# Linear attention followed by two top-2 mixture-of-experts layers with layer norms

A Trainium2 kernel in raw Bass, and a series of changes to it. Each change is traced through the code, then its result is given.

The kernel runs its phases one after another: `attention_phase`, `routing_phase`, `expert_phase` with Gelu experts, `between_phase` (normalisation and a second routing), `expert_phase` with gated Silu experts, and `final_phase`. Routing leaves slot-to-row indices in `IDX`. Each expert phase walks 40 units of 256 slots: the pool gathers rows, PE transposes and multiplies, ACT applies the activation and the gate, DVE splits operands into high and low parts, and the pool adds the results into `acc_dram` by indirect DMA. Buffers such as `xg`, `mg`, `gate` and `ysb` have one copy each and are reused by every unit. Hand-written semaphores order the engines; several are seeded before the first unit, so each wait's threshold has to count the seed.

## The inputs

The reference program's inputs, by name, type and shape:

~~~text
L0_attn_x: float32 [2, 2048, 256]
L0_attn_norm1_scale: float32 [256]
L0_attn_norm2_scale: float32 [256]
L0_attn_Wq: float32 [256, 256]
L0_attn_bq: float32 [256]
L0_attn_Wk: float32 [256, 256]
L0_attn_bk: float32 [256]
L0_attn_Wv: float32 [256, 256]
L0_attn_bv: float32 [256]
L0_attn_Wg: float32 [256, 256]
L0_attn_bg: float32 [256]
L0_attn_Wo: float32 [256, 256]
L0_attn_bo: float32 [256]
L0_attn_router_W: float32 [256, 8]
L0_attn_router_b: float32 [8]
L0_attn_W1: float32 [8, 256, 1024]
L0_attn_b1: float32 [8, 1024]
L0_attn_W2: float32 [8, 1024, 256]
L0_attn_b2: float32 [8, 256]
L0_ffn_ln_gamma: float32 [256]
L0_ffn_ln_beta: float32 [256]
L0_ffn_router_w: float32 [8, 256]
L0_ffn_w12: float32 [8, 2048, 256]
L0_ffn_w3: float32 [8, 256, 1024]
~~~

## The kernel

This version passes the check below. Parts that the changes do not touch are left out, as marked.

~~~python
from contextlib import ExitStack
import numpy as np
import concourse.bass as bass
from concourse import mybir
F32 = mybir.dt.float32
F32R = mybir.dt.float32r
BF16 = mybir.dt.bfloat16
I32 = mybir.dt.int32
ALU = mybir.AluOpType
ACT = mybir.ActivationFunctionType
AX_X = mybir.AxisListType.X
P = 128
BATCH, SEQ, D = 2, 2048, 256
N = BATCH * SEQ
NT = N // P
TPB = NT // BATCH
KD = D // P
H, DK = 16, 16
HALF = DK // 2
CHUNK = 64
E = 8
HPH = P // DK
SW = P + HPH
HID = 1024
NF = HID // P
CAP = 1280
SLOTS = E * CAP
TILES_E = CAP // P
UW = 256
UPE = CAP // UW
UNITS = E * UPE
UT = UW // P
SC = E * TILES_E
EPS = 1e-5
CLAMP = 10000.0
ROWS = N + 2 * P
WCHUNK = 344
C_ID, C_TRI, C_MASK = 0, P, 2 * P
C_IOTA = C_MASK + SW
C_REV = C_IOTA + P
C_TOK = C_REV + E
C_DIF = C_TOK + NT
C_DUMP = C_DIF + P
C_SEG = C_DUMP + SC
C_META = C_SEG + E * NT
C_EPS = C_META + 4
C_N = C_EPS + 2
# ... lines 48 to 69 left out
def by_partition(dram):
    return dram[0:N].rearrange("(p t) d -> p t d", t=NT)
def after(eng, sem, count, passed=None):
    if isinstance(count, int) and count <= 0:
        return
    eng.wait_ge(sem, count)
    if passed is not None:
        eng.sem_inc(passed, 1)
LEAD = 3
LAG = 2
LOOP_FROM = 4
LOOP_STEPS = (NT - LOOP_FROM - LEAD) // 2
# ... lines 82 to 98 left out
def attention_phase(nc, bank, passed, io, X, cst, small, wraw, ws0):
    used = []
    with ExitStack() as ctx:
        def sb(name, shape, dt=F32):
            return ctx.enter_context(nc.sbuf_tensor("A_" + name, shape, dt))
        def sem(name):
            used.append(nc.alloc_semaphore(name="A_" + name))
            return used[-1]
# ... lines 107 to 153 left out
        LATER = 6
# ... lines 155 to 213 left out
        def _(pool):
            nc.gpsimd.memset(mhalf[:, :], -0.5).then_inc(s_cst, 1)
            nc.gpsimd.memset(zeros[:, :], 0.0).then_inc(s_cst, 1)
            nc.gpsimd.memset(va[:, :, :, :], 1.0).then_inc(s_cst, 1)
            nc.gpsimd.memset(wraw[:, 4 * HID:LOOP_STEPS * WCHUNK], 0.0).then_inc(s_wz, 1)
            pool.wait_ge(s_cst, 3)
            pool.wait_ge(xg[0], 32)
            def step(at):
                if (t := at(-2)) is not None:
                    after(pool, s_ssq2, t.n + 1, s_pass)
                    after(pool, s_xn, t.n - 1, s_pass)
                    nc.gpsimd.tensor_tensor(r2[:, t.b:t.b + 1], ssq2[:, t.b:t.b + 1], mhalf[:, :], ALU.pow).then_inc(s_r2, 1)
                if (t := at(-1)) is not None:
                    after(pool, s_g, t.n + 1, s_pass)
                    after(pool, s_on, t.n + 1, s_pass)
                    after(pool, s_to, t.n - 1, s_pass)
                    nc.gpsimd.tensor_tensor(og[:, t.b, :], on[:, t.b, :], gt[:, t.b, :], ALU.mult).then_inc(s_og, 1)
                if (t := at(1)) is not None:
                    if isinstance(t.n, int) and t.n == 0:
                        pool.wait_ge(loads, 16 * LATER)
                    after(pool, s_qk, t.n + 1, s_pass)
                    after(pool, s_rot, t.n, s_pass)
                    for a in range(2):
                        sn = rope[:, t.i, HALF + a * HALF:HALF + (a + 1) * HALF]
                        nc.gpsimd.tensor_tensor(halves(rb[:, :])[:, :, a, :], halves(qk[:, :])[:, :, 1 - a, :],
                                                sn.unsqueeze(1).to_broadcast([P, 2 * H, HALF]), ALU.mult).then_inc(s_rb, 1)
                if (t := at(3)) is not None:
                    after(pool, s_ssq1, t.n + 1, s_pass)
                    after(pool, s_xs, t.n - 1, s_pass)
                    nc.gpsimd.tensor_tensor(r1[:, t.b:t.b + 1], ssq1[:, t.b:t.b + 1], mhalf[:, :], ALU.pow).then_inc(s_r1, 1)
                if (t := at(-1)) is not None:
                    after(pool, s_x1, t.n - 1, s_pass)
                    nc.gpsimd.tensor_tensor(xb[:, t.b, :], X[:, t.T, :], bo[:, :], ALU.add).then_inc(s_xb, 1)
                if (t := at(-2)) is not None:
                    after(pool, s_xb, t.n + 1, s_pass)
                    after(pool, s_x1, t.n + 1, s_pass)
                    nc.gpsimd.tensor_tensor(X[:, t.T, :], X[:, t.T, :], x1[:, t.b, :], ALU.add).then_inc(s_xacc, 1)
                if (t := at(0)) is not None:
                    after(pool, s_th, t.n + 1, s_pass)
                    nc.gpsimd.tensor_scalar(gt[:, t.b, :], gt[:, t.b, :], 0.5, 0.5, ALU.mult, ALU.add).then_inc(s_g, 1)
            def all_x():
                for q in range(1, 4):
                    pool.wait_ge(xg[q], 32)
            def weight_lows(j):
                cols = bass.ds(j * WCHUNK, WCHUNK)
                after(pool, s_wsh, j + 1, s_pass)
                nc.gpsimd.tensor_tensor(ws0[:, 1, cols], wraw[:, cols], ws0[:, 0, cols].bitcast(F32), ALU.subtract).then_inc(s_wsl, 1)
            run_tiles(pool, step, all_x, weight_lows)
        @block.scalar
        def _(act):
            for k in range(KD):
                act.wait_ge(s_w, k + 1)
                nc.scalar.activation(wsp[:, 0, k, :], wqkvg[:, k, :], ACT.Copy).then_inc(s_wh, 1)
            act.wait_ge(xg[0], 32)
            def step(at):
                if (t := at(-2)) is not None:
# ... lines 270 to 295 left out
                if (t := at(0)) is not None:
                    after(act, s_vg, 2 * t.n + 2)
                    nc.scalar.activation(gt[:, t.b, :], gt[:, t.b, :], ACT.Tanh, scale=0.5).then_inc(s_th, 1)
                if (t := at(-1)) is not None:
                    after(act, s_to, t.n + 1)
# ... lines 301 to 309 left out
            def all_x():
                for q in range(1, 4):
                    act.wait_ge(xg[q], 32)
                act.wait_ge(s_wst, 16 * 5)
            def weight_highs(j):
# ... lines 315 to 318 left out
        def _(dve):
# ... lines 320 to 333 left out
            def step(at):
                if (t := at(-2)) is not None:
# ... lines 336 to 339 left out
                    after(dve, s_xn, t.n - 1)
                    nc.vector.tensor_tensor(x1[:, t.b, :], wo_ps, xb[:, t.b, :], ALU.add).then_inc(s_x1, 1)
                if (t := at(0)) is not None:
                    after(dve, s_ex, t.n + 1)
                    after(dve, s_sa, 2 * t.n - 2)
                    after(dve, s_tq, t.n - 1)
                    nc.vector.scalar_tensor_tensor(out=phi[:, t.b, :], in0=rot[:, t.b, :], scalar=0.0, in1=neg[:, t.b, :],
                                                   op0=ALU.max, op1=ALU.add).then_inc(s_phi, 1)
                if (t := at(0)) is not None:
                    after(dve, s_pj1, t.n + 1)
                    after(dve, s_sa, 2 * t.n - 2)
                    nc.vector.tensor_tensor(va[:, t.b, :, 0:P], b_p1[:, 0:D].rearrange("p (k c) -> p k c", k=KD),
                                            bqkvg[:, 2 * D:3 * D].rearrange("p (k c) -> p k c", k=KD), ALU.add).then_inc(s_vg, 1)
                if (t := at(-1)) is not None:
                    after(dve, s_num, t.n + 1)
                    nc.vector.tensor_scalar(den[:, :, :], num_ps[:, :, P:SW], 1e-6, None, ALU.add).then_inc(s_den, 1)
                    after(dve, s_den, t.n + 1)
                    after(dve, s_on, t.n)
# ... lines 358 to 367 left out
                if (t := at(0)) is not None:
                    after(dve, s_og, t.n - 1)
                    nc.vector.tensor_tensor(gt[:, t.b, :], b_p1[:, D:2 * D], bqkvg[:, 3 * D:4 * D], ALU.add).then_inc(s_vg, 1)
                if (t := at(1)) is not None:
                    after(dve, s_pj0, t.n + 1)
                    after(dve, s_rb, 2 * t.n)
                    nc.vector.tensor_tensor(qk[:, :], b_p0[:, :], bqkvg[:, 0:2 * D], ALU.add).then_inc(s_qk, 1)
                if (t := at(0)) is not None:
                    mask(t, 0)
                if (t := at(2)) is not None:
                    after(dve, s_xT, t.n + 1)
                    after(dve, s_pj1, t.n - 1)
                    nc.vector.tensor_tensor(xT[:, t.b, 1, :, :], tx_ps, xT[:, t.b, 0, :, :].bitcast(F32), ALU.subtract).then_inc(s_xl, 1)
                if (t := at(1)) is not None:
                    after(dve, s_qk, t.n + 1)
# ... lines 383 to 387 left out
                if (t := at(1)) is not None:
                    after(dve, s_rb, 2 * t.n + 2)
                    after(dve, s_ra, t.n + 1)
                    nc.vector.tensor_tensor(rot[:, t.b, :], ra[:, :], rb[:, :], ALU.add).then_inc(s_rot, 1)
                    after(dve, s_rot, t.n + 1)
                    nc.vector.tensor_scalar(neg[:, t.b, :], rot[:, t.b, :], 0.0, None, ALU.min).then_inc(s_mn, 1)
# ... lines 394 to 483 left out
DVE_PAIRS = 14
ACT_PAIRS = 2 * NT - DVE_PAIRS
class Routing:
    def __init__(self, nc, bank, ctx, io, tag, first, IDX, cst, bias):
        def sb(name, shape, dt=F32):
            return ctx.enter_context(nc.sbuf_tensor(f"{tag}_{name}", shape, dt))
        def sem(name):
            return ctx.enter_context(nc.semaphore(f"{tag}_{name}"))
# ... lines 492 to 522 left out
    def constants(self, pool):
        nc, cst = self.nc, self.cst
        nc.gpsimd.memset(self.ones[:, :], 1.0).then_inc(self.s_set, 1)
        nc.gpsimd.tensor_copy(self.tri[:, :], cst[:, C_TRI:C_TRI + P]).then_inc(self.s_set, 1)
        nc.gpsimd.tensor_scalar(self.tok2[:, :], cst[:, C_TOK:C_TOK + NT], 2.0, 0.0, ALU.mult, ALU.add).then_inc(self.s_set, 1)
    def rows(self, act):
        nc = self.nc
# ... lines 530 to 535 left out
    def store(self, sp):
        sp.wait_ge(self.s_meta, 1)
        sp.dma_start(by_partition(self.io["meta"]), self.META[:, :, :]).then_inc(self.s_ms, 16)
        sp.wait_ge(self.s_ms, 16)
    def select(self, dve):
        nc, cst = self.nc, self.cst
        V = nc.vector
# ... lines 543 to 546 left out
        def chain(ins):
            done[0] += 1
            ins.then_inc(self.s_v, 1)
            dve.wait_ge(self.s_v, done[0])
        def over_e(ap):
            return ap.unsqueeze(2).to_broadcast([P, NT, E])
        chain(V.tensor_tensor(LG[:, :, :], lg_ps, self.bias[:, :].unsqueeze(1).to_broadcast([P, NT, E]), ALU.add))
        if not self.first:
            chain(V.tensor_scalar(LG[:, :, :], LG[:, :, :], CLAMP, -CLAMP, ALU.min, ALU.max))
        for c in range(2):
# ... lines 557 to 563 left out
            if c == 0:
                chain(V.scalar_tensor_tensor(out=LG[:, :, :], in0=oh[:, 0, :, :], scalar=-3e38, in1=LG[:, :, :],
                                             op0=ALU.mult, op1=ALU.add))
        V.tensor_tensor(self.sel[:, :, :].rearrange("p e t -> p t e"), oh[:, 0, :, :], oh[:, 1, :, :], ALU.add).then_inc(self.s_sel, 1)
        dve.wait_ge(self.s_ex, 1)
        chain(V.tensor_scalar(self.den[:, :], self.ex[:, :], 1.0, 0.0 if self.first else 1e-12, ALU.add, ALU.add))
# ... lines 570 to 585 left out
        chain(V.tensor_scalar(self.pci[:, 0, :, :], self.inv[:, :, :], P - 1, None, ALU.bitwise_and))
        V.tensor_scalar(self.brow[:, :, :], self.pci[:, 0, :, :], -1.0, 0.5, ALU.mult, ALU.add).then_inc(self.s_pc, 1)
        V.tensor_copy(self.pcf[:, :, :, :], self.pci[:, :, :, :]).then_inc(self.s_pc, 1)
        dve.wait_ge(self.s_pc, 2)
# ... lines 590 to 595 left out
                            ALU.mult).then_inc(self.s_col, 1)
            if not by_act:
                V.tensor_scalar(self.row[:, n, :], self.iota, self.pcf[:, 0, c, T:T + 1], 0.5, ALU.is_ge,
                                ALU.subtract).then_inc(self.s_rowd, 1)
        V.tensor_tensor(META[:, :, 3], META[:, :, 2], self.ex[:, :], ALU.mult).then_inc(self.s_meta, 1)
        dve.wait_ge(self.s_f, 1)
        V.tensor_copy(self.steps[:, :], self.bank[2][:, 0:SC]).then_inc(self.s_fs, 1)
        v_ps = self.bank[2][:, P:P + SC]
        dve.wait_ge(self.s_f, 2)
        chain(V.scalar_tensor_tensor(out=self.free[:, :], in0=v_ps, scalar=0.0, in1=cst[:, C_DUMP:C_DUMP + SC],
                                     op0=ALU.is_equal, op1=ALU.mult))
        V.scalar_tensor_tensor(out=self.IDX[:, 0:SC], in0=v_ps, scalar=-1.0, in1=self.free[:, :], op0=ALU.add, op1=ALU.add)
    def place(self, pe):
        nc, bank = self.nc, self.bank
        pe.wait_ge(self.s_set, 2)
        pe.wait_ge(self.s_sel, 1)
        cols = self.sel[:, :, :].rearrange("p e t -> p (e t)")
        nc.tensor.matmul(bank[1][:, 0:NT * E], self.ones[:, :], cols, start=True, stop=True).then_inc(self.s_rank, 1)
        nc.tensor.matmul(bank[3][:, 0:NT * E], self.tri[:, :], cols, start=True, stop=True).then_inc(self.s_rank, 1)
        for n in range(2 * NT):
            pe.wait_ge(self.s_col, n + 1)
            if n < ACT_PAIRS:
                pe.wait_ge(self.s_row, n + 1)
            else:
                pe.wait_ge(self.s_rowd, n - ACT_PAIRS + 1)
            ins = nc.tensor.matmul(bank[2][:, 0:SC], self.row[:, n, :], self.col[:, n, :], start=(n == 0), stop=(n == 2 * NT - 1))
        ins.then_inc(self.s_f, 1)
        pe.wait_ge(self.s_fs, 1)
        nc.tensor.matmul(bank[2][:, P:P + SC], self.cst[:, C_DIF:C_DIF + P], self.steps[:, :], start=True, stop=True).then_inc(self.s_f, 1)
def routing_phase(nc, bank, io, IDX, cst, bias, used):
    with ExitStack() as ctx:
        R = Routing(nc, bank, ctx, io, "R1", True, IDX, cst, bias)
        block = ctx.enter_context(nc.Block())
        @block.sync
        def _(sp):
            R.store(sp)
        @block.gpsimd
        def _(pool):
            R.constants(pool)
            nc.clear_and_free_semaphores(used)
        @block.scalar
        def _(act):
            R.rows(act)
        @block.vector
        def _(dve):
            R.select(dve)
        @block.tensor
        def _(pe):
            R.place(pe)
def expert_phase(nc, bank, passed, io, tag, glu, IDX, scb, cst, wraw, ws):
    xn_dram, acc_dram, w_dram = (io["xn2"], io["acc2"], io["w_ffn"]) if glu else (io["xn1"], io["acc1"], io["w_moe"])
    qw = 1536 if glu else 1024
    w2_at = 4096 if glu else 2048
    with ExitStack() as ctx:
        def sb(name, shape, dt=F32):
            return ctx.enter_context(nc.sbuf_tensor(f"{tag}_{name}", shape, dt))
        def sem(name):
            return ctx.enter_context(nc.semaphore(f"{tag}_{name}"))
        xg = sb("xg", [P, UT, D])
        mg = sb("mg", [P, UT, 4])
        gm = sb("gm", [P, UT, 2])
        gate = sb("gate", [P, UT])
        xraw = sb("xraw", [P, KD, UW])
        xT = sb("xT", [P, 2, KD, UW], F32R)
        hT = sb("hT", [P, 2, NF, UW], F32R)
        hraw = sb("hraw", [P, 4, UW])
        sg = sb("sg", [P, 4, UW]) if glu else None
        yraw = None if glu else sb("yraw", [P, UT, D])
        ysb = sb("ysb", [P, UT, D])
        warm = sb("warm", [P, 1])
        b1 = None if glu else sb("b1", [P, E * NF])
        b2 = None if glu else sb("b2", [P, E, D])
        s_ld, s_gx, s_gm, s_gp, s_gt, s_tg, s_xr, s_xh, s_xl = map(
            sem, ("ld", "gx", "gm", "gp", "gt", "tg", "xr", "xh", "xl"))
        s_hd, s_sg, s_hh, s_hl = map(sem, ("hd", "sg", "hh", "hl"))
        s_hm = sem("hm") if glu else None
        s_y, s_ye, s_yb, s_yf, s_ys, s_wld, s_wh, s_wl = map(sem, ("y", "ye", "yb", "yf", "ys", "wld", "wh", "wl"))
        s_pass_pe, s_pass_sp = passed["pe"], passed["sp"]
        RING = 4
        s_free = s_hm if glu else s_sg
        b_y, b_t = bank[4:6], bank[6]
        t_ps = b_t[:, :].rearrange("p (k n) -> p k n", k=KD)
        ident = cst[:, C_ID:C_ID + P]
        next_w = 0 if glu else 1536
        def experts(eng, unit, at_expert=None):
            def one(e, s, last):
                if at_expert:
                    at_expert(e, s, last)
                width = next_w if last else qw
                with eng.Fori(0, UPE - 1) as c:
                    unit(e, c, e * UPE + c, s, width, True)
                unit(e, UPE - 1, e * UPE + (UPE - 1), s, 0, not last)
            with eng.Fori(0, E // 2 - 1) as ee:
                for s in range(2):
                    one(ee * 2 + s, s, False)
            one(E - 2, 0, False)
            one(E - 1, 1, True)
        block = ctx.enter_context(nc.Block())
        @block.sync
        def _(sp):
            if not glu:
                sp.dma_start(b1[:, :], io["b1"]).then_inc(s_ld, 16)
                sp.dma_start(b2[:, :, :].rearrange("p e d -> p (e d)"), io["b2"].partition_broadcast(P)).then_inc(s_ld, 16)
            sp.wait_ge(s_tg, 1)
            def next_weights(e, s, last):
                if not last:
                    after(sp, s_wl, e * 4 + 4, s_pass_sp)
                    sp.dma_start(wraw[:, 0:4 * qw], w_dram[bass.ds(e + 1, 1)].rearrange("a p n -> p (a n)")).then_inc(s_wld, 16)
                elif not glu:
                    sp.wait_ge(s_wl, e * 4 + 4)
                    sp.dma_start(wraw[:, :], io["w_ffn"][0]).then_inc(s_wld, 16)
            with sp.Fori(0, E // 2 - 1) as ee:
                for s in range(2):
                    next_weights(ee * 2 + s, s, False)
            next_weights(E - 2, 0, False)
            next_weights(E - 1, 1, True)
        @block.gpsimd
        def _(pool):
            def at_slots(u, j):
                return bass.IndirectOffsetOnAxis(ap=IDX[:, u * UT + j:u * UT + j + 1], axis=0)
            def x_rows(u):
                for j in range(UT):
                    nc.gpsimd.indirect_dma_start(out=xg[:, j, :], out_offset=None, in_=xn_dram,
                                                 in_offset=at_slots(u, j)).then_inc(s_gx, 16)
            def meta_rows(u):
                for j in range(UT):
                    nc.gpsimd.indirect_dma_start(out=mg[:, j, :], out_offset=None, in_=io["meta"],
                                                 in_offset=at_slots(u, j)).then_inc(s_gm, 16)
            def add_rows(u):
                for j in range(UT):
                    nc.gpsimd.indirect_dma_start(out=acc_dram, out_offset=at_slots(u, j), in_=ysb[:, j, :], in_offset=None,
                                                 compute_op=ALU.add).then_inc(s_ys, 16)
            x_rows(0)
            meta_rows(0)
            pool.wait_ge(s_tg, 1)
            x_rows(1)
            for u in range(UNITS):
                if u + 2 < UNITS:
                    pool.wait_ge(s_tg, u + 2)
                    x_rows(u + 2)
                if u + 1 < UNITS:
                    pool.wait_ge(s_gt, u + 1)
                    meta_rows(u + 1)
                if u > 0:
                    pool.wait_ge(s_ys, 16 * UT * u)
                pool.sem_inc(s_yf, 1)
                pool.wait_ge(s_yb, UT * (u + 2))
                add_rows(u)
            pool.wait_ge(s_ys, 16 * UT * UNITS)
        @block.scalar
        def _(act):
            def raw_rows():
                for k in range(KD):
                    nc.scalar.activation(xraw[:, k, :], t_ps[:, k, :], ACT.Identity, scale=scb[:, k:k + 1],
                                         bias=scb[:, KD + k:KD + k + 1]).then_inc(s_xr, 1)
            nc.scalar.activation(warm[:, :], cst[:, C_EPS:C_EPS + 1], ACT.Silu if glu else ACT.Gelu)
            act.sem_inc(s_sg, RING)
            act.sem_inc(s_yb, UT)
            if glu:
                act.sem_inc(s_ye, UT)
            else:
                act.wait_ge(s_ld, 16 * 2)
            act.wait_ge(s_tg, 1)
            raw_rows()
            def unit(e, c, u, s, width, more):
                for f in range(NF):
                    g = u * NF + f
                    act.wait_ge(s_hd, g + 1)
                    ps = bank[f % RING]
                    if glu:
                        act.wait_ge(s_hm, g + 1)
                        nc.scalar.activation(sg[:, f % RING, :], ps[:, 0:UW], ACT.Silu).then_inc(s_sg, 1)
                    else:
                        act.wait_ge(s_hl, g + 1)
                        nc.scalar.activation(hraw[:, f % RING, :], ps[:, 0:UW], ACT.Gelu,
                                             bias=b1[:, bass.ds(e * NF + f, 1)]).then_inc(s_sg, 1)
                if more:
                    act.wait_ge(s_tg, u + 2)
                    act.wait_ge(s_xl, u + 1)
                    raw_rows()
                if width:
                    act.wait_ge(s_wld, e * 16 + 16)
                    act.wait_ge(s_y, e * UPE + 1)
                    nc.scalar.activation(ws[1 - s][:, 0, bass.ds(c * width, width)], wraw[:, bass.ds(c * width, width)],
                                         ACT.Copy).then_inc(s_wh, 1)
                act.wait_ge(s_gt, u + 1)
                act.wait_ge(s_yf, u + 1)
                if glu:
                    act.wait_ge(s_y, u + 2)
                    for j in range(UT):
                        nc.scalar.activation(ysb[:, j, :], b_y[j][:, 0:D], ACT.Copy, scale=gate[:, j:j + 1]).then_inc(s_ye, 1)
                    act.wait_ge(s_ye, u * UT + 2 * UT)
                    act.sem_inc(s_yb, UT)
                else:
                    for j in range(UT):
                        act.wait_ge(s_ye, u * UT + (UT + j + 1))
                        nc.scalar.activation(ysb[:, j, :], yraw[:, j, :], ACT.Copy, scale=gate[:, j:j + 1]).then_inc(s_yb, 1)
            experts(act, unit)
        @block.vector
        def _(dve):
            V = nc.vector
            def split_rows(n):
                dve.wait_ge(s_xr, 2 * n)
                V.tensor_copy(xT[:, 0, :, :], xraw[:, :, :]).then_inc(s_xh, 1)
                dve.wait_ge(s_xh, n)
                V.tensor_tensor(xT[:, 1, :, :], xraw[:, :, :], xT[:, 0, :, :].bitcast(F32), ALU.subtract).then_inc(s_xl, 1)
            dve.sem_inc(s_hl, RING)
            if glu:
                dve.sem_inc(s_hm, RING)
            dve.sem_inc(s_wl, 4)
            if not glu:
                dve.sem_inc(s_ye, UT)
                dve.wait_ge(s_ld, 16 * 2)
            split_rows(1)
            def unit(e, c, u, s, width, more):
                def product(f):
                    dve.wait_ge(s_sg, u * NF + f + 1 + RING)
                    dve.wait_ge(s_hl, u * NF + f + 1)
                    V.tensor_tensor(hraw[:, f % RING, :], sg[:, f % RING, :], bank[f % RING][:, UW:2 * UW],
                                    ALU.mult).then_inc(s_hm, 1)
                def high(f):
                    if f == 0:
                        dve.wait_ge(s_y, u + 1)
                    dve.wait_ge(s_hm if glu else s_sg, u * NF + f + 1 + RING)
                    V.tensor_copy(hT[:, 0, f, :], hraw[:, f % RING, :]).then_inc(s_hh, 1)
                def low(f):
                    dve.wait_ge(s_hh, u * NF + f + 1)
                    V.tensor_tensor(hT[:, 1, f, :], hraw[:, f % RING, :], hT[:, 0, f, :].bitcast(F32),
                                    ALU.subtract).then_inc(s_hl, 1)
                lag = 1 if glu else 0
                for f in range(NF + 1 + lag):
                    if glu and f < NF:
                        product(f)
                    if lag <= f < NF + lag:
                        high(f - lag)
                    if f > lag:
                        low(f - 1 - lag)
                if more:
                    split_rows(u + 2)
                if width:
                    dve.wait_ge(s_wh, e * 4 + c + 1)
                    V.tensor_tensor(ws[1 - s][:, 1, bass.ds(c * width, width)], wraw[:, bass.ds(c * width, width)],
                                    ws[1 - s][:, 0, bass.ds(c * width, width)].bitcast(F32), ALU.subtract).then_inc(s_wl, 1)
                dve.wait_ge(s_gm, u * (16 * UT) + 16 * UT)
                dve.wait_ge(s_yb, u * UT + UT)
                V.scalar_tensor_tensor(out=gm[:, :, :], in0=mg[:, :, 0:2], scalar=cst[:, bass.ds(e + C_REV, 1)], in1=mg[:, :, 2:4],
                                       op0=ALU.is_equal, op1=ALU.mult).then_inc(s_gp, 1)
                dve.wait_ge(s_gp, u + 1)
                V.tensor_tensor(gate[:, :], gm[:, :, 0], gm[:, :, 1], ALU.add).then_inc(s_gt, 1)
                if not glu:
                    dve.wait_ge(s_y, u + 2)
                    for j in range(UT):
                        V.tensor_tensor(yraw[:, j, :], b_y[j][:, 0:D], b2[:, bass.ds(e, 1), :].rearrange("p a d -> p (a d)"),
                                        ALU.add).then_inc(s_ye, 1)
            experts(dve, unit)
        @block.tensor
        def _(pe):
            def turn_rows(n):
                pe.wait_ge(s_gx, n * 16 * UT)
                for j in range(UT):
                    for k in range(KD):
                        ins = nc.tensor.transpose(t_ps[:, k, j * P:(j + 1) * P], xg[:, j, k * P:(k + 1) * P], ident)
                ins.then_inc(s_tg, 1)
            def product(out, wts, mov, first, last):
                wh, wl = wts
                mh, ml = mov
                nc.tensor.matmul(out, wh, mh, start=first, stop=False)
                nc.tensor.matmul(out, wh, ml, start=False, stop=False)
                return nc.tensor.matmul(out, wl, mh, start=False, stop=last)
            pe.sem_inc(s_y, 1)
            turn_rows(1)
            def unit(e, c, u, s, width, more):
                w = ws[s]
                pe.wait_ge(s_xl, u + 1)
                for f in range(NF):
                    pe.wait_ge(s_free, u * NF + f + 1)
                    for g in range(2 if glu else 1):
                        for k in range(KD):
                            at = k * (2 * HID if glu else HID) + g * HID + f * P
                            ins = product(bank[f % RING][:, g * UW:(g + 1) * UW],
                                          [w[:, a, at:at + P] for a in range(2)],
                                          [xT[:, a, k, :] for a in range(2)], k == 0, k == KD - 1)
                    ins.then_inc(s_hd, 1)
                if more:
                    turn_rows(u + 2)
                pe.wait_ge(s_ye, u * UT + UT)
                for f in range(NF):
                    pe.wait_ge(s_hl, u * NF + f + 1 + RING)
                    for j in range(UT):
                        ins = product(b_y[j][:, 0:D], [hT[:, a, f, j * P:(j + 1) * P] for a in range(2)],
                                      [w[:, a, w2_at + f * D:w2_at + (f + 1) * D] for a in range(2)], f == 0, f == NF - 1)
                ins.then_inc(s_y, 1)
            def weights(e, s, last):
                after(pe, s_wl, e * 4 + 4, s_pass_pe)
            experts(pe, unit, weights)
G = 4
GROUPS = NT // G
def between_phase(nc, bank, io, X, IDX, cst, small):
    with ExitStack() as ctx:
        def sb(name, shape, dt=F32):
            return ctx.enter_context(nc.sbuf_tensor(f"C1_{name}", shape, dt))
        def sem(name):
            return ctx.enter_context(nc.semaphore(f"C1_{name}"))
        bias = sb("bias", [P, E])
        R = Routing(nc, bank, ctx, io, "R2", False, IDX, cst, bias)
# ... lines 901 to 917 left out
        BY_ACT = 3
        turn_banks = bank[1:5] + bank[6:8]
        def turned(g, r):
            return turn_banks[(g * G + r) % 6][:, 0:D].rearrange("p (k t) -> p k t", k=KD)
        def evicted(eng, n):
            if n % G < BY_ACT:
                eng.wait_ge(s_xTa, n // G * BY_ACT + n % G + 1)
            else:
                eng.wait_ge(s_xTd, n // G * (G - BY_ACT) + n % G - BY_ACT + 1)
        block = ctx.enter_context(nc.Block())
        @block.sync
        def _(sp):
            for g in range(GROUPS):
                t = slice(g * G, (g + 1) * G)
                sp.dma_start(X[:, t, :], by_partition(io["acc1"])[:, t, :]).then_inc(s_ldx[g], 16)
            for g in range(GROUPS):
                t = slice(g * G, (g + 1) * G)
                sp.wait_ge(s_xr, (g + 1) * G)
                sp.dma_start(by_partition(io["xn2"])[:, t, :], xr[:, g % 2, :, :]).then_inc(s_sx[g % 2], 16)
            for g in range(GROUPS):
                t = slice(g * G, (g + 1) * G)
                sp.wait_ge(s_x2, (g + 1) * G)
                sp.dma_start(by_partition(io["acc2"])[:, t, :], X[:, t, :]).then_inc(s_sa, 16)
            R.store(sp)
            for h in range(2):
                sp.wait_ge(s_sx[h], 16 * (GROUPS // 2))
            sp.wait_ge(s_sa, 16 * GROUPS)
        @block.gpsimd
        def _(pool):
            R.constants(pool)
            for g in range(GROUPS):
                pool.wait_ge(s_nb, g + 1)
                for r in range(G):
                    pool.wait_ge(s_xr, g * G + r + 1)
                    nc.gpsimd.tensor_scalar(X[:, g * G + r, :], X[:, g * G + r, :], rs[:, g, 0, r:r + 1], nb[:, g, 0, r:r + 1],
                                            ALU.mult, ALU.add).then_inc(s_x2, 1)
        @block.scalar
        def _(act):
            nc.scalar.activation(warm[:, :], eps, ACT.Sqrt)
            def roots(g):
                act.wait_ge(s_mv, (g + 1) * G)
                if g >= 1:
                    act.wait_ge(s_rs, g)
                nc.scalar.activation(sd[:, g % 2, 0, :], mv[:, g % 2, :, 1], ACT.Sqrt, bias=eps).then_inc(s_sd, 1)
                nc.scalar.activation(sd[:, g % 2, 1, :], mv[:, g % 2, :, 1], ACT.Sqrt, bias=eps2, scale=1.0 + EPS).then_inc(s_sd, 1)
            def normal(g):
                act.wait_ge(s_nb, g + 1)
                if g >= 2:
                    act.wait_ge(s_sx[g % 2], 16 * (g // 2))
                    act.wait_ge(s_tr, (g - 1) * G)
                for r in range(G):
                    nc.scalar.activation(xr[:, g % 2, r, :], X[:, g * G + r, :], ACT.Identity, scale=rs[:, g, 1, r:r + 1],
                                         bias=nb[:, g, 1, r:r + 1]).then_inc(s_xr, 1)
            def evict(g):
                if g >= 2:
                    act.wait_ge(s_rt, (g - 1) * G)
                for r in range(BY_ACT):
                    act.wait_ge(s_tr, g * G + r + 1)
                    nc.scalar.activation(xrT[:, g % 2, r, :, :], turned(g, r), ACT.Copy).then_inc(s_xTa, 1)
            for g in range(GROUPS + 2):
                if g < GROUPS:
                    roots(g)
                if 0 <= g - 1 < GROUPS:
                    normal(g - 1)
                if 0 <= g - 2:
                    evict(g - 2)
            R.rows(act)
        @block.vector
        def _(dve):
            V = nc.vector
            for k in range(KD):
                V.tensor_scalar(wrg[:, k, :], wr2[:, k, :], scb[:, k:k + 1], None, ALU.mult).then_inc(s_fold, 1)
                V.tensor_scalar(beta[:, k, :], ident, 0.0, scb[:, KD + k:KD + k + 1], ALU.mult, ALU.add).then_inc(s_fold, 1)
            dve.wait_ge(s_bias, 1)
            V.tensor_copy(bias[:, :], bank[5][:, 0:E]).then_inc(s_bias, 1)
            def moments(g):
                dve.wait_ge(s_ldx[g], 16)
                for r in range(G):
                    V.bn_stats(st[:, g % 2, r, :], X[:, g * G + r, :]).then_inc(s_bs, 1)
                if g >= 1:
                    scales(g - 1)
                if g >= 2:
                    dve.wait_ge(s_sd, 2 * (g - 1))
                for r in range(G):
                    dve.wait_ge(s_bs, g * G + r + 1)
                    V.bn_aggr(mv[:, g % 2, r, :], st[:, g % 2, r, :]).then_inc(s_mv, 1)
            def scales(g):
                dve.wait_ge(s_sd, 2 * (g + 1))
                V.reciprocal(rs[:, g, :, :], sd[:, g % 2, :, :]).then_inc(s_rs, 1)
                dve.wait_ge(s_rs, g + 1)
                dve.wait_ge(s_mv, (g + 1) * G)
                V.scalar_tensor_tensor(out=nb[:, g, :, :], in0=mv[:, g % 2, :, 0].unsqueeze(1).to_broadcast([P, 2, G]), scalar=-1.0,
                                       in1=rs[:, g, :, :], op0=ALU.mult, op1=ALU.mult).then_inc(s_nb, 1)
            def evict(g):
                if g >= 2:
                    dve.wait_ge(s_rt, (g - 1) * G)
                for r in range(BY_ACT, G):
                    dve.wait_ge(s_tr, g * G + r + 1)
                    V.tensor_copy(xrT[:, g % 2, r, :, :], turned(g, r)).then_inc(s_xTd, 1)
            for g in range(GROUPS + 2):
                if g < GROUPS:
                    moments(g)
                elif g == GROUPS:
                    scales(g - 1)
                if 0 <= g - 2:
                    evict(g - 2)
            dve.wait_ge(s_rt, NT)
            dve.wait_ge(s_bias, 2)
            R.select(dve)
        @block.tensor
        def _(pe):
            pe.wait_ge(s_fold, 2 * KD)
            for k in range(KD):
                ins = nc.tensor.matmul(bank[5][:, 0:E], beta[:, k, :], wr2[:, k, :], start=(k == 0), stop=(k == KD - 1))
            ins.then_inc(s_bias, 1)
            def turn(g):
                for r in range(G):
                    if g * G + r >= 6:
                        evicted(pe, g * G + r - 6)
                    pe.wait_ge(s_xr, g * G + r + 1)
                    for k in range(KD):
                        ins = nc.tensor.transpose(turned(g, r)[:, k, :], xr[:, g % 2, r, k * P:(k + 1) * P], ident)
                    ins.then_inc(s_tr, 1)
            def logits(g):
                for r in range(G):
                    evicted(pe, g * G + r)
                    for k in range(KD):
                        ins = nc.tensor.matmul(bank[0][:, D + (g * G + r) * E:D + (g * G + r + 1) * E], xrT[:, g % 2, r, k, :],
                                               wrg[:, k, :], start=(k == 0), stop=(k == KD - 1))
                    ins.then_inc(s_rt, 1)
            for g in range(GROUPS + 1):
                if g < GROUPS:
                    turn(g)
                if g >= 1:
                    logits(g - 1)
            R.place(pe)
def final_phase(nc, io, X, cst):
    with ExitStack() as ctx:
        def sb(name, shape, dt=F32):
            return ctx.enter_context(nc.sbuf_tensor(f"C2_{name}", shape, dt))
        def sem(name):
            return ctx.enter_context(nc.semaphore(f"C2_{name}"))
# ... lines 1060 to 1072 left out
        def _(sp):
            for g in range(GROUPS):
                t = slice(g * G, (g + 1) * G)
                sp.dma_start(X[:, t, :], by_partition(io["acc2"])[:, t, :]).then_inc(s_ldx[g], 16)
            for g in range(GROUPS):
                t = slice(g * G, (g + 1) * G)
                sp.wait_ge(s_xo, (g + 1) * G)
                sp.dma_start(rows[:, t, :], xo[:, t, :]).then_inc(s_out, 16)
            sp.wait_ge(s_out, 16 * GROUPS)
        @block.scalar
        def _(act):
            nc.scalar.activation(warm[:, :], eps, ACT.Sqrt)
            def root(g):
                act.wait_ge(s_mv, (g + 1) * G)
                nc.scalar.activation(sd[:, g, :], mv[:, g * G:(g + 1) * G, 1], ACT.Sqrt, bias=eps).then_inc(s_sd, 1)
            def normal(g):
                act.wait_ge(s_nb, g + 1)
                for r in range(G):
                    nc.scalar.activation(xo[:, g * G + r, :], X[:, g * G + r, :], ACT.Identity, scale=rs[:, g, r:r + 1],
                                         bias=nb[:, g, r:r + 1]).then_inc(s_xo, 1)
            for g in range(GROUPS + 1):
                if g < GROUPS:
                    root(g)
                if g >= 1:
                    normal(g - 1)
        @block.vector
        def _(dve):
            V = nc.vector
            def scales(g):
                dve.wait_ge(s_sd, g + 1)
                V.reciprocal(rs[:, g, :], sd[:, g, :]).then_inc(s_rs, 1)
                dve.wait_ge(s_rs, g + 1)
                dve.wait_ge(s_mv, (g + 1) * G)
                V.scalar_tensor_tensor(out=nb[:, g, :], in0=mv[:, g * G:(g + 1) * G, 0], scalar=-1.0, in1=rs[:, g, :],
                                       op0=ALU.mult, op1=ALU.mult).then_inc(s_nb, 1)
            for g in range(GROUPS):
                dve.wait_ge(s_ldx[g], 16)
                for r in range(G):
                    V.bn_stats(st[:, g * G + r, :], X[:, g * G + r, :]).then_inc(s_bs, 1)
                if g >= 1:
                    scales(g - 1)
                for r in range(G):
                    dve.wait_ge(s_bs, g * G + r + 1)
                    V.bn_aggr(mv[:, g * G + r, :], st[:, g * G + r, :]).then_inc(s_mv, 1)
            scales(GROUPS - 1)
def build(nc, io):
    with ExitStack() as ctx:
        def sb(name, shape, dt=F32):
            return ctx.enter_context(nc.sbuf_tensor(name, shape, dt))
        bank = [ctx.enter_context(nc.psum_tensor(f"bank{i}", [P, 512], F32)) for i in range(8)]
        passed = {e: ctx.enter_context(nc.semaphore(f"passed_{e}")) for e in ("pool", "act", "pe", "sp")}
        X = sb("X", [P, NT, D])
        IDX = sb("IDX", [P, SC], I32)
        cst = sb("cst", [P, C_N])
        small = {"rbias": sb("rbias", [P, E]), "sc_moe": sb("sc_moe", [P, 2 * KD]), "sc_ffn": sb("sc_ffn", [P, 2 * KD]),
                 "wr2": sb("wr2", [P, KD, E])}
        wraw = sb("wraw", [P, 4 * 1536])
        ws0 = sb("ws0", [P, 2, 6144], F32R)
        used = attention_phase(nc, bank, passed, io, X, cst, small, wraw, ws0)
        routing_phase(nc, bank, io, IDX, cst, small["rbias"], used)
        with nc.sbuf_tensor("ws1a", [P, 2, 4096], F32R) as ws1:
            expert_phase(nc, bank, passed, io, "E1", False, IDX, small["sc_moe"], cst, wraw, (ws0, ws1))
        between_phase(nc, bank, io, X, IDX, cst, small)
        with nc.sbuf_tensor("ws1b", [P, 2, 6144], F32R) as ws1:
            expert_phase(nc, bank, passed, io, "E2", True, IDX, small["sc_ffn"], cst, wraw, (ws0, ws1))
        final_phase(nc, io, X, cst)
def kernel(**inputs):
# ... lines 1140 to 1171 left out
    io = {k[3:]: nc.dram_tensor(k, v.shape, mybir.dt.from_np(v.dtype), kind="ExternalInput").ap() for k, v in arrays.items()}
    io["out"] = nc.dram_tensor("out_0", (BATCH, SEQ, D), F32, kind="ExternalOutput").ap()
    for name, width in (("xn1", D), ("xn2", D), ("acc1", D), ("acc2", D), ("meta", 4)):
        io[name] = nc.dram_tensor(name, (ROWS, width), F32, kind="Internal").ap()
# ... lines 1176 to 1179 left out
~~~

## The check

Each version is built for the chip and then run in the instruction-level simulator with its race detector on. The run must end, and the outputs must be finite and agree with the reference within bounds. A version can fail by a data race (a PSUM bank conflict among them), a semaphore race, a deadlock, NaN or inf, wrong values, a read of memory that it has not written, or a refusal by the build. The simulator fills memory that was never written with NaN and refuses most reads of bytes that still belong to an earlier tile.

## Change 1, to the kernel above

~~~diff
--- before.py
+++ after.py
@@ -605,6 +605,7 @@
         chain(V.scalar_tensor_tensor(out=self.free[:, :], in0=v_ps, scalar=0.0, in1=cst[:, C_DUMP:C_DUMP + SC],
                                      op0=ALU.is_equal, op1=ALU.mult))
         V.scalar_tensor_tensor(out=self.IDX[:, 0:SC], in0=v_ps, scalar=-1.0, in1=self.free[:, :], op0=ALU.add, op1=ALU.add)
+        V.tensor_scalar(self.IDX[:, SC:SC + UT], cst[:, C_DUMP:C_DUMP + UT], -1.0, None, ALU.add)
     def place(self, pe):
         nc, bank = self.nc, self.bank
         pe.wait_ge(self.s_set, 2)
@@ -652,6 +653,8 @@
         def sem(name):
             return ctx.enter_context(nc.semaphore(f"{tag}_{name}"))
         xg = sb("xg", [P, UT, D])
+        istx = sb("istx", [P, UT], I32)
+        isty = sb("isty", [P, UT], I32)
         mg = sb("mg", [P, UT, 4])
         gm = sb("gm", [P, UT, 2])
         gate = sb("gate", [P, UT])
@@ -665,12 +668,12 @@
         warm = sb("warm", [P, 1])
         b1 = None if glu else sb("b1", [P, E * NF])
         b2 = None if glu else sb("b2", [P, E, D])
-        s_ld, s_gx, s_gm, s_gp, s_gt, s_tg, s_xr, s_xh, s_xl = map(
-            sem, ("ld", "gx", "gm", "gp", "gt", "tg", "xr", "xh", "xl"))
+        s_ld, s_ix, s_iy, s_gx, s_gm, s_gp, s_gt, s_tg, s_xr, s_xh, s_xl = map(
+            sem, ("ld", "ix", "iy", "gx", "gm", "gp", "gt", "tg", "xr", "xh", "xl"))
         s_hd, s_sg, s_hh, s_hl = map(sem, ("hd", "sg", "hh", "hl"))
         s_hm = sem("hm") if glu else None
         s_y, s_ye, s_yb, s_yf, s_ys, s_wld, s_wh, s_wl = map(sem, ("y", "ye", "yb", "yf", "ys", "wld", "wh", "wl"))
-        s_pass_pe, s_pass_sp = passed["pe"], passed["sp"]
+        s_pass, s_pass_pe, s_pass_sp = passed["pool"], passed["pe"], passed["sp"]
         RING = 4
         s_free = s_hm if glu else s_sg
         b_y, b_t = bank[4:6], bank[6]
@@ -711,37 +714,38 @@
             next_weights(E - 1, 1, True)
         @block.gpsimd
         def _(pool):
-            def at_slots(u, j):
-                return bass.IndirectOffsetOnAxis(ap=IDX[:, u * UT + j:u * UT + j + 1], axis=0)
-            def x_rows(u):
+            def gather(index):
                 for j in range(UT):
-                    nc.gpsimd.indirect_dma_start(out=xg[:, j, :], out_offset=None, in_=xn_dram,
-                                                 in_offset=at_slots(u, j)).then_inc(s_gx, 16)
-            def meta_rows(u):
+                    nc.gpsimd.indirect_dma_start(
+                        out=xg[:, j, :], out_offset=None, in_=xn_dram,
+                        in_offset=bass.IndirectOffsetOnAxis(ap=index[:, j:j + 1], axis=0)).then_inc(s_gx, 16)
+            def unit(e, c, u, s, width, more):
+                after(pool, s_gt, u + 1, s_pass)
+                nc.gpsimd.tensor_copy(isty[:, :], IDX[:, bass.ds(u * UT, UT)]).then_inc(s_iy, 1)
+                after(pool, s_iy, u + 1, s_pass)
                 for j in range(UT):
-                    nc.gpsimd.indirect_dma_start(out=mg[:, j, :], out_offset=None, in_=io["meta"],
-                                                 in_offset=at_slots(u, j)).then_inc(s_gm, 16)
-            def add_rows(u):
+                    nc.gpsimd.indirect_dma_start(
+                        out=mg[:, j, :], out_offset=None, in_=io["meta"],
+                        in_offset=bass.IndirectOffsetOnAxis(ap=isty[:, j:j + 1], axis=0)).then_inc(s_gm, 16)
+                if more:
+                    after(pool, s_tg, u + 2, s_pass)
+                    nc.gpsimd.tensor_copy(istx[:, :], IDX[:, bass.ds(u * UT + 2 * UT, UT)]).then_inc(s_ix, 1)
+                    after(pool, s_ix, u + 1, s_pass)
+                    gather(istx)
+                after(pool, s_yb, u * UT + 2 * UT, s_pass)
                 for j in range(UT):
-                    nc.gpsimd.indirect_dma_start(out=acc_dram, out_offset=at_slots(u, j), in_=ysb[:, j, :], in_offset=None,
-                                                 compute_op=ALU.add).then_inc(s_ys, 16)
-            x_rows(0)
-            meta_rows(0)
+                    nc.gpsimd.indirect_dma_start(
+                        out=acc_dram, out_offset=bass.IndirectOffsetOnAxis(ap=isty[:, j:j + 1], axis=0),
+                        in_=ysb[:, j, :], in_offset=None, compute_op=ALU.add).then_inc(s_ys, 16)
+                after(pool, s_ys, u * (16 * UT) + 16 * UT, s_pass)
+                pool.sem_inc(s_yf, 1)
+            gather(IDX[:, 0:UT])
+            pool.sem_inc(s_gt, 1)
+            pool.sem_inc(s_yf, 1)
             pool.wait_ge(s_tg, 1)
-            x_rows(1)
-            for u in range(UNITS):
-                if u + 2 < UNITS:
-                    pool.wait_ge(s_tg, u + 2)
-                    x_rows(u + 2)
-                if u + 1 < UNITS:
-                    pool.wait_ge(s_gt, u + 1)
-                    meta_rows(u + 1)
-                if u > 0:
-                    pool.wait_ge(s_ys, 16 * UT * u)
-                pool.sem_inc(s_yf, 1)
-                pool.wait_ge(s_yb, UT * (u + 2))
-                add_rows(u)
-            pool.wait_ge(s_ys, 16 * UT * UNITS)
+            gather(IDX[:, UT:2 * UT])
+            experts(pool, unit)
+            pool.wait_ge(s_gx, 16 * UT * (UNITS + 1))
         @block.scalar
         def _(act):
             def raw_rows():
@@ -1122,7 +1126,7 @@
         bank = [ctx.enter_context(nc.psum_tensor(f"bank{i}", [P, 512], F32)) for i in range(8)]
         passed = {e: ctx.enter_context(nc.semaphore(f"passed_{e}")) for e in ("pool", "act", "pe", "sp")}
         X = sb("X", [P, NT, D])
-        IDX = sb("IDX", [P, SC], I32)
+        IDX = sb("IDX", [P, SC + UT], I32)
         cst = sb("cst", [P, C_N])
         small = {"rbias": sb("rbias", [P, E]), "sc_moe": sb("sc_moe", [P, 2 * KD]), "sc_ffn": sb("sc_ffn", [P, 2 * KD]),
                  "wr2": sb("wr2", [P, KD, E])}
~~~

The gpsimd loop of `expert_phase` is rolled into a `unit` run by `experts`, with indices staged through `istx` and `isty`, `s_gt` seeded by the pool, and `IDX` widened by `UT` columns. Two things are to be checked: whether the gather past the last unit uses row indices already written in `IDX`, and whether `act.wait_ge(s_gt, u + 1)` holds ACT until `gate` for unit `u` is written.

`unit` gathers block `u + 2` from `IDX[:, bass.ds(u * UT + 2 * UT, UT)]` while `more` holds. With `UT` 2, `SC` 80 and 40 units, only unit 39 has `more` false, so unit 38 reads furthest: columns 80 and 81. The line added to `select` writes `SC:SC + UT` with the dump value less one, the value that an empty slot in columns 0 and 1 gets through `free`. The first place holds.

`pool.sem_inc(s_gt, 1)` puts `s_gt` at 1 before any gate exists, and DVE's write of `gate` for unit `u` raises it to `u + 2`. `act.wait_ge(s_gt, u + 1)` is met by the gate of unit `u - 1`, or at unit 0 by the seed.

With `glu` off, ACT also waits on `s_ye` for `yraw`, which DVE writes after `gate`. With `glu` on, `s_y` at `u + 2` reaches back through PE only to `s_hl`, the unit's last `low`, and `s_yf` covers unit `u - 1`. DVE's `split_rows`, `ws`, `gm` and `gate` instructions come after that `low`. In the second call, ACT's `scale=gate[:, j:j + 1]` is unordered against the write of `gate`.

Verdict: it fails with a data race.

Result: the version failed with a data race.

~~~text
RaceCondition: Single-core race (core 0)
READ(E2_gate) without proper synchronization with prior op WRITE(E2_gate) which is DVE instruction #1747, but this READ is only synchronized with DVE instructions through #1742.
Prior Instruction I-8130 : DVE TensorTensor wait:S[E2_gp]>=R[DVE_tmp_8013] out=[dt.float32@E2_gate_set:[[2, 128], [1, 2]]] in=[dt.float32@E2_gm_set:[[4, 128], [2, 2]], dt.float32@E2_gm_set+1:[[4, 128], [2, 2]]] op=AluOpType.add  update:S[E2_gt]++1
Current Instruction I-7518 : ACT Activation wait:S[E2_y]>=R[Activation_tmp_7490] out=[dt.float32@E2_ysb_set:[[512, 128], [1, 256]]] in=[dt.float32@bank4_set:[[512, 128], [1, 256]], 0, dt.float32@E2_gate_set:[[2, 128], [1, 1]], 0] func=ActivationFunctionType.Copy  update:S[E2_ye]++1
~~~

## Change 2, to the kernel above

This one passes the check and is taken as given; a later change starts from it.

~~~diff
--- before.py
+++ after.py
@@ -652,6 +652,8 @@
         def sem(name):
             return ctx.enter_context(nc.semaphore(f"{tag}_{name}"))
         xg = sb("xg", [P, UT, D])
+        istx = sb("istx", [P, UT], I32)
+        isty = sb("isty", [P, UT], I32)
         mg = sb("mg", [P, UT, 4])
         gm = sb("gm", [P, UT, 2])
         gate = sb("gate", [P, UT])
@@ -665,12 +667,12 @@
         warm = sb("warm", [P, 1])
         b1 = None if glu else sb("b1", [P, E * NF])
         b2 = None if glu else sb("b2", [P, E, D])
-        s_ld, s_gx, s_gm, s_gp, s_gt, s_tg, s_xr, s_xh, s_xl = map(
-            sem, ("ld", "gx", "gm", "gp", "gt", "tg", "xr", "xh", "xl"))
+        s_ld, s_ix, s_iy, s_gx, s_gm, s_gp, s_gt, s_tg, s_xr, s_xh, s_xl = map(
+            sem, ("ld", "ix", "iy", "gx", "gm", "gp", "gt", "tg", "xr", "xh", "xl"))
         s_hd, s_sg, s_hh, s_hl = map(sem, ("hd", "sg", "hh", "hl"))
         s_hm = sem("hm") if glu else None
         s_y, s_ye, s_yb, s_yf, s_ys, s_wld, s_wh, s_wl = map(sem, ("y", "ye", "yb", "yf", "ys", "wld", "wh", "wl"))
-        s_pass_pe, s_pass_sp = passed["pe"], passed["sp"]
+        s_pass, s_pass_pe, s_pass_sp = passed["pool"], passed["pe"], passed["sp"]
         RING = 4
         s_free = s_hm if glu else s_sg
         b_y, b_t = bank[4:6], bank[6]
@@ -1122,7 +1124,7 @@
         bank = [ctx.enter_context(nc.psum_tensor(f"bank{i}", [P, 512], F32)) for i in range(8)]
         passed = {e: ctx.enter_context(nc.semaphore(f"passed_{e}")) for e in ("pool", "act", "pe", "sp")}
         X = sb("X", [P, NT, D])
-        IDX = sb("IDX", [P, SC], I32)
+        IDX = sb("IDX", [P, SC + UT], I32)
         cst = sb("cst", [P, C_N])
         small = {"rbias": sb("rbias", [P, E]), "sc_moe": sb("sc_moe", [P, 2 * KD]), "sc_ffn": sb("sc_ffn", [P, 2 * KD]),
                  "wr2": sb("wr2", [P, KD, E])}
~~~

## Change 3, on top of change 2

~~~diff
--- before.py
+++ after.py
@@ -605,6 +605,7 @@
         chain(V.scalar_tensor_tensor(out=self.free[:, :], in0=v_ps, scalar=0.0, in1=cst[:, C_DUMP:C_DUMP + SC],
                                      op0=ALU.is_equal, op1=ALU.mult))
         V.scalar_tensor_tensor(out=self.IDX[:, 0:SC], in0=v_ps, scalar=-1.0, in1=self.free[:, :], op0=ALU.add, op1=ALU.add)
+        V.tensor_scalar(self.IDX[:, SC:SC + UT], cst[:, C_DUMP:C_DUMP + UT], -1.0, None, ALU.add)
     def place(self, pe):
         nc, bank = self.nc, self.bank
         pe.wait_ge(self.s_set, 2)
@@ -713,37 +714,38 @@
             next_weights(E - 1, 1, True)
         @block.gpsimd
         def _(pool):
-            def at_slots(u, j):
-                return bass.IndirectOffsetOnAxis(ap=IDX[:, u * UT + j:u * UT + j + 1], axis=0)
-            def x_rows(u):
+            def gather(index):
                 for j in range(UT):
-                    nc.gpsimd.indirect_dma_start(out=xg[:, j, :], out_offset=None, in_=xn_dram,
-                                                 in_offset=at_slots(u, j)).then_inc(s_gx, 16)
-            def meta_rows(u):
+                    nc.gpsimd.indirect_dma_start(
+                        out=xg[:, j, :], out_offset=None, in_=xn_dram,
+                        in_offset=bass.IndirectOffsetOnAxis(ap=index[:, j:j + 1], axis=0)).then_inc(s_gx, 16)
+            def unit(e, c, u, s, width, more):
+                after(pool, s_gt, u + 1, s_pass)
+                nc.gpsimd.tensor_copy(isty[:, :], IDX[:, bass.ds(u * UT, UT)]).then_inc(s_iy, 1)
+                after(pool, s_iy, u + 1, s_pass)
                 for j in range(UT):
-                    nc.gpsimd.indirect_dma_start(out=mg[:, j, :], out_offset=None, in_=io["meta"],
-                                                 in_offset=at_slots(u, j)).then_inc(s_gm, 16)
-            def add_rows(u):
+                    nc.gpsimd.indirect_dma_start(
+                        out=mg[:, j, :], out_offset=None, in_=io["meta"],
+                        in_offset=bass.IndirectOffsetOnAxis(ap=isty[:, j:j + 1], axis=0)).then_inc(s_gm, 16)
+                if more:
+                    after(pool, s_tg, u + 2, s_pass)
+                    nc.gpsimd.tensor_copy(istx[:, :], IDX[:, bass.ds(u * UT + 2 * UT, UT)]).then_inc(s_ix, 1)
+                    after(pool, s_ix, u + 1, s_pass)
+                    gather(istx)
+                after(pool, s_yb, u * UT + UT, s_pass)
                 for j in range(UT):
-                    nc.gpsimd.indirect_dma_start(out=acc_dram, out_offset=at_slots(u, j), in_=ysb[:, j, :], in_offset=None,
-                                                 compute_op=ALU.add).then_inc(s_ys, 16)
-            x_rows(0)
-            meta_rows(0)
+                    nc.gpsimd.indirect_dma_start(
+                        out=acc_dram, out_offset=bass.IndirectOffsetOnAxis(ap=isty[:, j:j + 1], axis=0),
+                        in_=ysb[:, j, :], in_offset=None, compute_op=ALU.add).then_inc(s_ys, 16)
+                after(pool, s_ys, u * (16 * UT) + 16 * UT, s_pass)
+                pool.sem_inc(s_yf, 1)
+            gather(IDX[:, 0:UT])
+            pool.sem_inc(s_gt, 1)
+            pool.sem_inc(s_yf, 1)
             pool.wait_ge(s_tg, 1)
-            x_rows(1)
-            for u in range(UNITS):
-                if u + 2 < UNITS:
-                    pool.wait_ge(s_tg, u + 2)
-                    x_rows(u + 2)
-                if u + 1 < UNITS:
-                    pool.wait_ge(s_gt, u + 1)
-                    meta_rows(u + 1)
-                if u > 0:
-                    pool.wait_ge(s_ys, 16 * UT * u)
-                pool.sem_inc(s_yf, 1)
-                pool.wait_ge(s_yb, UT * (u + 2))
-                add_rows(u)
-            pool.wait_ge(s_ys, 16 * UT * UNITS)
+            gather(IDX[:, UT:2 * UT])
+            experts(pool, unit)
+            pool.wait_ge(s_gx, 16 * UT * (UNITS + 1))
         @block.scalar
         def _(act):
             def raw_rows():
@@ -752,7 +754,6 @@
                                          bias=scb[:, KD + k:KD + k + 1]).then_inc(s_xr, 1)
             nc.scalar.activation(warm[:, :], cst[:, C_EPS:C_EPS + 1], ACT.Silu if glu else ACT.Gelu)
             act.sem_inc(s_sg, RING)
-            act.sem_inc(s_yb, UT)
             if glu:
                 act.sem_inc(s_ye, UT)
             else:
@@ -780,7 +781,7 @@
                     act.wait_ge(s_y, e * UPE + 1)
                     nc.scalar.activation(ws[1 - s][:, 0, bass.ds(c * width, width)], wraw[:, bass.ds(c * width, width)],
                                          ACT.Copy).then_inc(s_wh, 1)
-                act.wait_ge(s_gt, u + 1)
+                act.wait_ge(s_gt, u + 2)
                 act.wait_ge(s_yf, u + 1)
                 if glu:
                     act.wait_ge(s_y, u + 2)
@@ -839,7 +840,7 @@
                     V.tensor_tensor(ws[1 - s][:, 1, bass.ds(c * width, width)], wraw[:, bass.ds(c * width, width)],
                                     ws[1 - s][:, 0, bass.ds(c * width, width)].bitcast(F32), ALU.subtract).then_inc(s_wl, 1)
                 dve.wait_ge(s_gm, u * (16 * UT) + 16 * UT)
-                dve.wait_ge(s_yb, u * UT + UT)
+                dve.wait_ge(s_ye if glu else s_yb, u * UT + UT if glu else u * UT)
                 V.scalar_tensor_tensor(out=gm[:, :, :], in0=mg[:, :, 0:2], scalar=cst[:, bass.ds(e + C_REV, 1)], in1=mg[:, :, 2:4],
                                        op0=ALU.is_equal, op1=ALU.mult).then_inc(s_gp, 1)
                 dve.wait_ge(s_gp, u + 1)
~~~

The gpsimd work of `expert_phase` becomes a rolled `unit` with staged indices, the `s_yb` seed is dropped, `s_gt` gains a pool seed, and the waits on both are renumbered. Two things are to be checked: whether the waits on `s_gt` and `s_yb` count the right unit under the new seeds, and whether `isty` and `istx` are rewritten only after the DMAs reading them have finished.

The pool adds 1 to `s_gt` first and DVE adds 1 per `gate`, so `s_gt` is `u + 2` once unit `u`'s gate is written, ACT's threshold exactly. `s_yb` now starts at 0 and gains `UT` per unit, so the pool's `u * UT + UT` means `ysb` of unit `u` is complete. DVE's wait is `u * UT` on `s_yb` without `glu`, and with it `u * UT + UT` on `s_ye`, which ACT seeds with `UT`. Both mean ACT has finished reading `gate` for unit `u - 1`.

`isty` is rewritten after `s_gt` reaches `u + 1`: gate `u - 1` exists, and DVE had waited for that unit's full `s_gm` count. The accumulating DMAs were awaited on `s_ys` at 32 per unit, and `s_yf` is raised after that wait, so ACT's `s_yf` at `u + 1` (one is the seed) means that unit `u - 1` has been added before `ysb` is rewritten. `istx` is rewritten after `s_tg` reaches `u + 2`, and `turn_rows(u + 2)` waited for `(u + 2) * 32` on `s_gx`, everything issued by then.

Unit 38's gather reads columns 80 and 81 of `IDX`, which `select` now writes, and the closing wait for 41 gathers matches 2 plus 39.

Verdict: it passes the check.

Result: the version passed the check.

## Change 4, on top of change 3

~~~diff
--- before.py
+++ after.py
@@ -754,6 +754,7 @@
                                          bias=scb[:, KD + k:KD + k + 1]).then_inc(s_xr, 1)
             nc.scalar.activation(warm[:, :], cst[:, C_EPS:C_EPS + 1], ACT.Silu if glu else ACT.Gelu)
             act.sem_inc(s_sg, RING)
+            act.sem_inc(s_yb, UT)
             if glu:
                 act.sem_inc(s_ye, UT)
             else:
~~~

The change makes ACT add `UT` to `s_yb` before the first unit of `expert_phase`. Two things are to be checked: whether the DVE wait on `s_yb` in the non-`glu` case keeps `gate` and `yraw` intact until ACT has read them, and whether `after(pool, s_yb, u * UT + UT, s_pass)` holds the accumulating DMAs until `ysb` for unit `u` is written.

Without `glu`, DVE waits for `u * UT` on `s_yb`. With the seed of 2, unit 1's threshold of 2 is met before ACT has scaled anything, so this line no longer protects `gate` or `yraw`. Another wait does: `high` waits on `s_sg` for unit `u`'s Gelu results, and ACT issues those after unit `u - 1`'s scaled copies. The Trainium skill's page "PSUM — Partial Sum Buffer" gives ScalarE's queue as strict FIFO, so the old `gate` and `yraw` have been read.

At unit 0 of the first call the pool passes `s_gt` at 1 on its own seed, then `s_iy`, `s_tg` at 2 and `s_ix`. `after(pool, s_yb, u * UT + UT, s_pass)` asks for 2, and `act.sem_inc(s_yb, UT)` has supplied 2.

PE raises `s_tg` to 2 in `turn_rows(2)`, ahead of its second product loop. ACT's first write of `ysb` needs `s_ye` at 3, which needs DVE's `yraw`, which needs `s_y` at 2 from the end of that loop. The accumulating DMAs therefore read `ysb` unwritten, its bytes at best left from a phase that has closed.

Verdict: it reads memory that it has not written, or goes out of bounds.

Result: the version read memory that it had not written, or went out of bounds.

~~~text
RuntimeError: Attempt to read data for sbuf tensor E1_ysb (id: 90) accessed memory that's potentially conflicting with
  - R1_col (line 489, 
~~~

## Change 5, on top of change 3

~~~diff
--- before.py
+++ after.py
@@ -732,7 +732,7 @@
                     nc.gpsimd.tensor_copy(istx[:, :], IDX[:, bass.ds(u * UT + 2 * UT, UT)]).then_inc(s_ix, 1)
                     after(pool, s_ix, u + 1, s_pass)
                     gather(istx)
-                after(pool, s_yb, u * UT + UT, s_pass)
+                after(pool, s_yb, u * UT + 2 * UT, s_pass)
                 for j in range(UT):
                     nc.gpsimd.indirect_dma_start(
                         out=acc_dram, out_offset=bass.IndirectOffsetOnAxis(ap=isty[:, j:j + 1], axis=0),
@@ -754,6 +754,7 @@
                                          bias=scb[:, KD + k:KD + k + 1]).then_inc(s_xr, 1)
             nc.scalar.activation(warm[:, :], cst[:, C_EPS:C_EPS + 1], ACT.Silu if glu else ACT.Gelu)
             act.sem_inc(s_sg, RING)
+            act.sem_inc(s_yb, UT)
             if glu:
                 act.sem_inc(s_ye, UT)
             else:
@@ -840,7 +841,7 @@
                     V.tensor_tensor(ws[1 - s][:, 1, bass.ds(c * width, width)], wraw[:, bass.ds(c * width, width)],
                                     ws[1 - s][:, 0, bass.ds(c * width, width)].bitcast(F32), ALU.subtract).then_inc(s_wl, 1)
                 dve.wait_ge(s_gm, u * (16 * UT) + 16 * UT)
-                dve.wait_ge(s_ye if glu else s_yb, u * UT + UT if glu else u * UT)
+                dve.wait_ge(s_yb, u * UT + UT)
                 V.scalar_tensor_tensor(out=gm[:, :, :], in0=mg[:, :, 0:2], scalar=cst[:, bass.ds(e + C_REV, 1)], in1=mg[:, :, 2:4],
                                        op0=ALU.is_equal, op1=ALU.mult).then_inc(s_gp, 1)
                 dve.wait_ge(s_gp, u + 1)
~~~

The change makes ACT seed `s_yb` with `UT`, raises the pool's wait on `s_yb` to `u * UT + 2 * UT`, and has DVE wait on `s_yb` at `u * UT + UT` for both settings of `glu`. Two things are to be checked: whether the pool's threshold implies that `ysb` for unit `u` is written, and whether the DVE threshold implies that ACT has read `gate` for unit `u - 1`.

ACT seeds `s_yb` with 2. Without `glu` each of the two scaled copies of a unit adds 1 on completion. With `glu`, ACT waits on `s_ye` at `u * UT + 2 * UT`, its own seed of 2 plus two copies for each of units 0 to `u`, and then adds 2 to `s_yb`. Either way `s_yb` is `2 * u + 4` once unit `u`'s `ysb` is complete, which equals `u * UT + 2 * UT`. At unit 39 the pool asks for 82, and the total is 2 plus 80.

DVE asks for `u * UT + UT`, or `2 * u + 2`: the seed and all of units 0 to `u - 1`. Those copies are the readers of `gate` and, without `glu`, of `yraw`, so both may be rewritten. At unit 0 the seed alone satisfies it.

ACT's seed precedes its first wait in both modes. To finish unit `u - 1`, ACT needs that unit's gate on `s_gt` and unit `u - 2`'s additions on `s_yf`; neither depends on DVE's gate for unit `u`. The waits close no circle.

Verdict: it passes the check.

Result: the version passed the check.

## Change 6, on top of change 3

~~~diff
--- before.py
+++ after.py
@@ -1034,9 +1034,10 @@
                 ins = nc.tensor.matmul(bank[5][:, 0:E], beta[:, k, :], wr2[:, k, :], start=(k == 0), stop=(k == KD - 1))
             ins.then_inc(s_bias, 1)
             def turn(g):
+                if g >= 2:
+                    pe.wait_ge(s_xTa, (g - 1) * BY_ACT)
+                    pe.wait_ge(s_xTd, (g - 1) * (G - BY_ACT))
                 for r in range(G):
-                    if g * G + r >= 6:
-                        evicted(pe, g * G + r - 6)
                     pe.wait_ge(s_xr, g * G + r + 1)
                     for k in range(KD):
                         ins = nc.tensor.transpose(turned(g, r)[:, k, :], xr[:, g % 2, r, k * P:(k + 1) * P], ident)
~~~

In `between_phase`, `turn` replaces its per-tile `evicted` wait with one wait per group on `s_xTa` and `s_xTd`, from the third group on. Two things are to be checked: whether each of the six `turn_banks` has been evicted before a transpose writes it again, and whether the counts awaited can be reached without PE work that lies behind the wait.

`turned(g, r)` picks `turn_banks[(g * G + r) % 6]`, and the six banks are 1, 2, 3, 4, 6 and 7. With `G` 4, tile 6, group 1 with `r` 2, lands on bank 1 again, where tile 0 was. The new waits stand under `if g >= 2`, so `turn(1)` awaits no eviction. Its remaining wait there is `s_xr` at 7, raised by ACT's `normal(1)`.

ACT's third pass runs `roots(2)`, `normal(1)`, then `evict(0)`, so `s_xr` at 7 comes before ACT's read of tile 0 in bank 1. PE's own `evicted` check of that tile is in `logits(0)`, which follows `turn(1)`. PE's transpose of tile 6 is unordered against ACT's copy from the same bank and partitions; the Trainium skill's page "PSUM — Partial Sum Buffer" says the hardware does not arbitrate such a collision.

The awaited counts are reachable: for group `g` they need `evict(g - 2)`, which rests on `turn(g - 2)` and earlier `logits`. They still cover only groups up to `g - 2`, while `r` 2 and 3 reuse banks of group `g - 1`.

Verdict: it fails with a data race.

Result: the version failed with a data race.

~~~text
PsumBankConflict: PSUM bank conflict (core 0): PE WRITE(bank1) and the earlier Activation READ(bank1) both use PSUM bank 1, partitions 0-31, and nothing orders them: the earlier instruction is Activation instruction #914 and engine PE is only synchronized with Activation instructions through #912. Two engines may not access one 2048-byte PSUM bank within the same 32-partition quadrant at the same time, reads included and whether or not their bytes overlap (here partitions 0-127 on Activation and 0-127 on PE): the bank is one single-ported RAM per partition and the hardware does not arbitrate. On trn2 the NEFF runs to completion and NRT reports TRAINIUM_NC_ERROR_TYPE_PSUM_COLLISION (NRT_EXEC_COMPLETED_WITH_ERR, code 1004), a colliding read can return corrupted data and a colliding Activation or DVE write is mostly dropped; measured for every pairing of a PE write, an Activation read or write and a DVE read or write in one block, clean across quadrants and across banks. Order the two with a semaphore wait, or put them on different banks. (neuron-cc's scheduler fences such pairs, in a pass concourse does not run; Tile serializes the accesses to each PSUM bank.)
[cut]
~~~
